# A change to a kernel

A Trainium2 kernel in raw Bass. Each change is traced through the code before it is run; then its result is given, and at the end why.

## The inputs

From the reference program:

~~~python
kernel_name = 'mk_macaron_d2_jaxref_r8_e0b0c8'
~~~

The reference program's inputs, by name, type and shape:

~~~text
L0_attn_x: float32 [4, 512, 128]
L0_attn_wq: float32 [128, 128]
L0_attn_wk: float32 [128, 128]
L0_attn_wv: float32 [128, 128]
L0_attn_out_w: float32 [128, 128]
L0_attn_out_b: float32 [128]
L0_ffn_q_node_w: float32 [15, 128]
L0_ffn_q_node_b: float32 [15]
L0_ffn_q_w1: float32 [16, 128, 64]
L0_ffn_q_b1: float32 [16, 64]
L0_ffn_q_w2: float32 [16, 64, 128]
L0_ffn_q_b2: float32 [16, 128]
L0_ffn_k_node_w: float32 [15, 128]
L0_ffn_k_node_b: float32 [15]
L0_ffn_k_w1: float32 [16, 128, 64]
L0_ffn_k_b1: float32 [16, 64]
L0_ffn_k_w2: float32 [16, 64, 128]
L0_ffn_k_b2: float32 [16, 128]
L0_ffn_v_node_w: float32 [15, 128]
L0_ffn_v_node_b: float32 [15]
L0_ffn_v_w1: float32 [16, 128, 64]
L0_ffn_v_b1: float32 [16, 64]
L0_ffn_v_w2: float32 [16, 64, 128]
L0_ffn_v_b2: float32 [16, 128]
L1_attn_norm_w: float32 [128]
L1_attn_W_in: float32 [128, 512]
L1_attn_conv_w: float32 [256, 4]
L1_attn_conv_b: float32 [256]
L1_attn_W_x: float32 [256, 96]
L1_attn_W_dt: float32 [64, 256]
L1_attn_b_dt: float32 [256]
L1_attn_A_log: float32 [256, 16]
L1_attn_D: float32 [256]
L1_attn_W_out: float32 [256, 128]
L1_ffn_gate_w: float32 [8, 128]
L1_ffn_gate_bias: float32 [8]
L1_ffn_w1: float32 [8, 256, 128]
L1_ffn_w2: float32 [8, 128, 256]
L1_ffn_w3: float32 [8, 256, 128]
L1_ffn_sw1: float32 [256, 128]
L1_ffn_sw2: float32 [128, 256]
L1_ffn_sw3: float32 [256, 128]
~~~

## The kernel

This version passes the check below. Parts that the changes do not touch are left out, as marked.

~~~python
from contextlib import ExitStack
import numpy as np
import concourse.bass as bass
from concourse import mybir
F32 = mybir.dt.float32
F32R = mybir.dt.float32r
BF16 = mybir.dt.bfloat16
ALU = mybir.AluOpType
ACT = mybir.ActivationFunctionType
AX_X = mybir.AxisListType.X
P = 128
T = 512
NT = T // P
BATCHES = 4
PAIRS = BATCHES // 2
LEAVES, LEAF_W, TREES = 16, 64, 3
M1 = LEAVES * LEAF_W // P
STEPS = TREES * M1
EXPERTS, MLPS = 8, 9
MSTEPS = MLPS * 2
HEADS, DH, SLOTS = 16, 8, 6
NSTATE, NHALF = 16, 2
EPS = 1e-5
LEAF_SCALE = float(np.float32(1.0) / np.sqrt(P).astype(np.float32))
HEAD_SCALE = float(1.0 / np.sqrt(np.float32(DH)))
LAYERS = ["ffn", "mha", "ffn", "moe", "mamba", "moe"]
UNITS = [(kind, batch) for kind in LAYERS for batch in range(2)]
COUNT = {kind: sum(1 for u in UNITS if u[0] == kind) for kind in LAYERS}
COUNT["unit"], COUNT["pair"] = len(UNITS), 1
PART_RUNS = [(0, 3, 0), (3, 2, 1), (5, 1, 2)]
QUADS = HEADS // 4
# ... lines 32 to 35 left out
def heads_plan():
# ... lines 37 to 41 left out
    for step in range(NS2):
        at = [int(early + rate * (step + n)) for n in range(2)]
        plan[step] = jobs[at[0]:at[1]]
        if step % STEPS_4 == 5 and step > STEPS_4:
            plan[step].append(("rows", step // STEPS_4 - 1))
    plan[NS2] = [("rows", QUADS - 1)]
    return plan
HEADS_PLAN = heads_plan()
RING_OF_4 = len(HEADS_PLAN[-1]) - 8
HEADS_JOBS = [job for step in sorted(HEADS_PLAN) for job in HEADS_PLAN[step]]
DVE_STAGES = {0: "stats", 2: "rows", 4: "rms", 6: "low", 8: "first", 10: "second", 12: "third",
              14: "fourth", 15: "ranks", 16: "combine", 17: "row"}
POOL_STAGES = {0: "guess", 3: "rms", 8: "exp 0", 9: "exp 1", 10: "exp 2", 11: "exp 3"}
ACT_STAGES = {5: "high", 8: "exp 0"}
PE_STAGES = {4: "turn", 7: "first", 9: "second", 11: "third", 13: "fourth", 18: "weights"}
HEAD_DVE_STAGES = {0: "stats", 2: "rows", 6: "low", 7: "first", 9: "second", 10: "third", 11: "fourth", 12: "k first",
                   14: "k second", 15: "k rest", 16: "k last"}
HEAD_ACT_STAGES = {5: "high", 10: "q 0", 11: "q 1", 12: "q 2", 15: "k 0", 16: "k 1", 17: "k 2"}
HEAD_PE_STAGES = {4: "turn", 7: "first", 9: "second", 12: "k first", 14: "k second"}
FFN_LAG = 7
MOE_LAG = 2
ATTEND_AT = {0: [("values", 0)], 1: [("score", 2), ("turn", 1)], 3: [("turn", 2), ("score", 3)],
             5: [("weigh", 0), ("weigh", 1), ("weigh", 2), ("turn", 3)], 7: [("weigh", 3)]}
EXPS = [f"exp {t}" for t in range(NT)]
HEAD_PARTS = [f"{side} {c}" for side in "qk" for c in range(3)]
HEAD_ROTATIONS = ["first", "second", "k first", "k second"]
HEAD_RESIDUALS = ["third", "fourth", "k rest", "k last"]
HEAD_LAG = 11
def stage_at(table, i, kind):
    late = ("turn", "high", "low")
    if kind == "mha" and table is not POOL_STAGES:
        for own, ahead in ((DVE_STAGES, HEAD_DVE_STAGES), (ACT_STAGES, HEAD_ACT_STAGES), (PE_STAGES, HEAD_PE_STAGES)):
            if table is own:
                return ahead.get(i)
    if kind == "mamba":
        kept = late + ("stats", "rows", "rms", "guess")
        table = {n + 2 * (name in late): name for n, name in table.items() if name in kept}
    return table.get(i)
MAX_ROW = SLOTS * DH
class Signal:
    def __init__(self, sem, kind, per, step=1):
        self.sem, self.kind, self.per, self.step = sem, kind, per, step
        self.made = 0
    def by(self, instruction):
        self.made += 1
        instruction.then_inc(self.sem, self.step)
    def at(self, k, i):
        assert 0 <= k * self.per + i and i < self.per and k < COUNT[self.kind]
        return (k * self.per + i + 1) * self.step
    def whole(self):
        assert self.made == self.per * COUNT[self.kind], (self.made, self.per, self.kind)
def program(nc, A, out):
    with ExitStack() as ctx:
        def sb(name, shape, dt=F32, stack=ctx):
            return stack.enter_context(nc.sbuf_tensor(name, shape, dt))
        def sem(name):
            return ctx.enter_context(nc.semaphore(name))
        bank = ctx.enter_context(nc.psum_tensor("bank", [P, 8, T], F32))
        fw1 = [sb(f"fw1_{s}", [P, TREES, M1 * P], F32R) for s in "hl"]
        fw2 = [sb(f"fw2_{s}", [P, TREES, M1, P], F32R) for s in "hl"]
        mw = [sb(f"mw_{s}", [P, MLPS, 6, P], F32R) for s in "hl"]
        aw = [sb(f"aw_{s}", [P, 5, P], F32R) for s in "hl"]
        win = [sb(f"win_{s}", [P, 4, P], F32R) for s in "hl"]
        rw = [sb(f"rw_{s}", [P, 96 + EXPERTS], F32R) for s in "hl"]
        biasw = sb("biasw", [P, TREES * (M1 * P + P)], BF16)
        b1w = biasw[:, 0:TREES * M1 * P].rearrange("p (t n) -> p t n", t=TREES)
        b2w = biasw[:, TREES * M1 * P:].rearrange("p (t n) -> p t n", t=TREES)
        owT = sb("owT", [P, P])
        out_b = sb("out_b", [P, P])
        half = sb("half", [P, NT, EXPERTS])
        euler = sb("euler", [P, NT, EXPERTS])
        wx = sb("wx", [P, NHALF, 96])
        wdt = sb("wdt", [64, NHALF, P])
# ... lines 115 to 120 left out
        amat = sb("amat", [P, NHALF, NSTATE])
        gate_b = sb("gate_b", [P, EXPERTS])
        tri = sb("tri", [P, EXPERTS, EXPERTS])
        ident = sb("ident", [P, P])
        cbf = sb("cbf", [P, 3, P], BF16)
# ... lines 126 to 128 left out
        X = sb("X", [P, 2, NT, P])
        xn = sb("xn", [P, 2, NT, P])
        xT = [sb(f"xT_{s}", [P, 2, T], F32R) for s in "hl"]
        R = sb("R", [P, 2, TREES, T], BF16)
        xm = [R[:, p, 0:2, :].rearrange("p a t -> p (a t)").bitcast(F32).rearrange("p (t d) -> p t d", t=NT)
              for p in range(2)]
        cmp = [R[:, p, 1:3, :].rearrange("p a t -> p (a t)").bitcast(F32)
               .rearrange("p (c t a b) -> p c t a b", c=2, t=NT, a=EXPERTS) for p in range(2)]
        dbit = sb("dbit", [96, T], BF16)
        st = sb("st", [P, NT, 6])
        mv = sb("mv", [P, NT, 2])
        small = sb("small", [P, 8, NT])
        preload, y0, ve, y2, rstd, gmax, gsum, grec = (small[:, i, :] for i in range(8))
        gbuf = sb("gbuf", [P, 8, NT, EXPERTS])
        glog, gexp, gsc, gbi, grank, gcmb, gr1, gr2 = (gbuf[:, i] for i in range(8))
        cparts = sb("cparts", [P, NT, 96], BF16)
        s = ExitStack()
        stage_fw1 = sb("stage_fw1", [P, TREES, M1 * P], F32, s)
        stage_fw2 = sb("stage_fw2", [P, TREES, M1, P], F32, s)
        stage_b = sb("stage_b", [P, TREES * (M1 * P + P)], F32, s)
        rest_b = sb("rest_b", [P, TREES * (M1 * P + P)], F32, s)
        stage_m8 = sb("stage_m8", [P, 6 * P], F32, s)
        s.close()
        stage_ma, stage_mb = stage_fw1[:].rearrange("p t n -> p (t n)"), stage_fw2[:].rearrange("p t m d -> p (t m d)")
        spare = R[:].rearrange("p a b t -> p (a b t)").bitcast(F32)
        stage_aw, stage_win, stage_rw = spare[:, 0:640], spare[:, 640:1152], spare[:, 1152:1152 + 96 + EXPERTS]
        mwf = [mw[c][:].rearrange("p e n d -> p (e n d)") for c in range(2)]
        HALF_MW = EXPERTS * 3 * P
        splits = [("fw1_in", [fw1[c][:].rearrange("p t n -> p (t n)") for c in range(2)],
                   stage_fw1[:].rearrange("p t n -> p (t n)")),
                  ("fw2_in", [fw2[c][:].rearrange("p t m d -> p (t m d)") for c in range(2)],
                   stage_fw2[:].rearrange("p t m d -> p (t m d)")),
                  ("small_in", [aw[c][:].rearrange("p n d -> p (n d)") for c in range(2)], stage_aw),
                  ("small_in", [win[c][:].rearrange("p n d -> p (n d)") for c in range(2)], stage_win),
                  ("small_in", [rw[c][:] for c in range(2)], stage_rw),
                  ("small_in", [mwf[c][:, 2 * HALF_MW:] for c in range(2)], stage_m8[:]),
                  ("mwa_in", [mwf[c][:, 0:HALF_MW] for c in range(2)], stage_ma),
                  ("mwb_in", [mwf[c][:, HALF_MW:2 * HALF_MW] for c in range(2)], stage_mb)]
        s = ExitStack()
        f_h = [sb(f"f_h{c}", [P, 4, T], F32R, s) for c in "hl"]
        f_q = [sb(f"f_q{c}", [P, T], F32R, s) for c in "hl"]
        f_k = [sb(f"f_k{c}", [P, T], F32R, s) for c in "hl"]
        f_vT = sb("f_vT", [P, T], F32, s)
        f_v = sb("f_v", [P, NT, P], F32, s)
        f_p = sb("f_p", [P, 2, T], F32, s)
        f_pT = sb("f_pT", [P, NT, T], F32, s)
        f_s = sb("f_s", [P, 5, NT], F32, s)
        s.close()
        s = ExitStack()
        m_sl = sb("m_sl", [P, 2, T], F32, s)
        m_t = sb("m_t", [P, 2, T], F32, s)
        m_h = sb("m_h", [P, 3, T], F32, s)
        m_hh = [sb(f"m_hh{c}", [P, 3, T], F32R, s) for c in "hl"]
        m_yT = sb("m_yT", [P, T], F32, s)
        s.close()
        s = ExitStack()
        a_q = sb("a_q", [P, HEADS // 2, T], BF16, s)
        a_k = sb("a_k", [P, HEADS, T], BF16, s)
        a_v = sb("a_v", [P, NT, HEADS, 32], F32, s)
        a_p = sb("a_p", [P, 4, 2, T], F32, s)
# ... lines 189 to 198 left out
        def a_rot(p):
            return [xn[:, b].rearrange("p t d -> p (t d)") for b in (p, 1 - p)]
# ... lines 201 to 212 left out
        n_bc = sb("n_bc", [96, T], BF16, s)
        n_r = sb("n_r", [96, T], F32, s)
        n_mid = sb("n_mid", [96, T], BF16, s)
        s.close()
        n_cv = n_cor = n_hc
        n_abs, n_u, n_ln, n_low, n_pos = n_db, n_h, n_da, n_cs, n_dtx
        stack_dram = nc.dram_tensor("stack_dram", [2, 2, P // 2, HEADS // 2, T], BF16, kind="Internal").ap()
        max_dram = nc.dram_tensor("max_dram", [QUADS, 12, T], BF16, kind="Internal").ap()
        signals = []
        def sig(name, kind, per, step=1):
            signals.append(Signal(sem(name), kind, per, step))
            return signals[-1]
        arrived = {name: sem(name) for name in ("fw1_in", "bias_in", "fw2_in", "small_in", "mwa_in", "mwb_in")}
        taps_done = sem("taps_done")
        rows_in = sem("rows_in")
        split_done = sem("split_done")
        setup_done = sem("setup_done")
        x_first = sem("x_first")
        x_last = sem("x_last")
        pair_done = sem("pair_done")
        low_done = sem("low_done")
        bias_act = sem("bias_act")
        bias_dve = sem("bias_dve")
        amat_done = sem("amat_done")
        unit_done = sem("unit_done")
# ... lines 238 to 261 left out
        f_lo = sig("f_lo", "ffn", STEPS)
        f_s2 = sig("f_s2", "ffn", STEPS)
        f_evh = sig("f_evh", "ffn", TREES)
        f_evl = sig("f_evl", "ffn", 2)
        f_vtr = sig("f_vtr", "ffn", 1)
        f_vok = sig("f_vok", "ffn", 1)
        f_sco = sig("f_sco", "ffn", NT)
        f_max = sig("f_max", "ffn", NT)
        f_prob = sig("f_prob", "ffn", NT)
        f_ptr = sig("f_ptr", "ffn", NT)
        f_pok = sig("f_pok", "ffn", NT)
        f_pv = sig("f_pv", "ffn", NT)
        m_a = sig("m_a", "moe", MSTEPS)
        m_b = sig("m_b", "moe", MSTEPS)
        m_cr = sig("m_cr", "moe", EXPERTS)
        m_silu = sig("m_silu", "moe", MSTEPS)
        m_ts = sig("m_ts", "moe", 2 * EXPERTS)
        m_hs = sig("m_hs", "moe", MSTEPS)
        m_hi = sig("m_hi", "moe", MSTEPS)
        m_lo = sig("m_lo", "moe", MSTEPS)
        m_s2 = sig("m_s2", "moe", MSTEPS)
        m_y = sig("m_y", "moe", 1)
        m_ytr = sig("m_ytr", "moe", 1)
        m_res = sig("m_res", "moe", 1)
        a_proj = sig("a_proj", "mha", 4)
# ... lines 287 to 290 left out
        a_res = sig("a_res", "mha", 4)
        a_fill = sig("a_fill", "pair", 3)
        a_vok = sig("a_vok", "mha", 1)
        a_wr = sig("a_wr", "mha", 12, 16)
        a_ldq = [sig(f"a_ldq_{n}", "mha", 1, 16) for n in range(2)]
        a_ldk = [sig(f"a_ldk_{n}", "mha", 2, 16) for n in range(2)]
        a_rld = sig("a_rld", "pair", 1, 16)
        a_s1 = sig("a_s1", "mha", QUADS * NS1)
        a_m1 = sig("a_m1", "mha", QUADS * NS1)
# ... lines 300 to 345 left out
        NU = len(UNITS)
        def runs_on(u):
            return UNITS[u] in (("ffn", 0), ("moe", 0))
        def done_before(u):
            return 4 * sum(not runs_on(v) for v in range(u))
        def unit_end(eng, j, u):
            if runs_on(u):
                return
            eng.drain().then_inc(unit_done, 1)
            if u < NU - 1:
                eng.wait_ge(unit_done, done_before(u + 1))
            else:
                eng.wait_ge(pair_done, j + 1)
        def job_bank(i):
            return (4, 5, 2, 3)[i % 4] if i < RING_OF_4 else 4 + i % 2
        def flat(ap):
            return ap.rearrange("p a b -> p (a b)")
# ... lines 363 to 365 left out
        NSMALL = 17
        @block.sync
        def _(sp):
            def load(dst, name, signal, part=slice(None)):
                sp.dma_start(dst, A[name][:, part] if name == "mw" else A[name]).then_inc(arrived[signal], 16)
            load(splits[0][2], "fw1", "fw1_in")
            load(stage_b[:], "bias", "bias_in")
            load(splits[1][2], "fw2", "fw2_in")
            small = [(stage_aw, "aw"), (stage_win, "win"), (stage_rw, "rw")] + \
                    [(t[:], name) for t, name in ((owT, "owT"), (wx, "wx"), (wdt, "wdt"), (wout, "wout"), (col, "col"),
                                                  (amat, "a_log"), (gate_b, "gate_b"), (tri, "tri"), (ident, "ident"),
                                                  (out_b, "out_b"), (cbf, "cbf"), (tree, "tree"), (pick, "pick"))]
            assert len(small) + 1 == NSMALL
            for dst, name in small:
                load(dst, name, "small_in")
            load(stage_m8[:], "mw", "small_in", slice(2 * HALF_MW, None))
            sp.dma_start(X[:, 0], A["x"][0].rearrange("t p d -> p t d")).then_inc(x_first, 16)
            sp.wait_ge(low_done, 1)
            load(stage_ma, "mw", "mwa_in", slice(0, HALF_MW))
            sp.wait_ge(low_done, 2)
            load(stage_mb, "mw", "mwb_in", slice(HALF_MW, 2 * HALF_MW))
            for side, name in enumerate(("q_rows", "k_rows")):
                for odd in range(2):
                    sp.dma_start(stack_dram[side, odd, MAX_ROW:], A[name][:, odd]).then_inc(rows_in, 16)
            sp.wait_ge(rows_in, 64)
            with sp.Fori(0, PAIRS) as j:
                sp.dma_start(X[:, 1], A["x"][bass.ds(j * 2 + 1, 1)].rearrange("o t p d -> p (o t) d")).then_inc(x_in, 16)
                for u, (kind, p) in enumerate(UNITS):
                    k = kth[u]
                    if kind == "mha":
                        if k % 2 == 0:
                            sp.wait_ge(unit_done, done_before(u))
                        else:
                            sp.wait_ge(a_s2.sem, a_s2.at(k - 1, NS2 - 1))
                        sp.wait_ge(a_wr.sem, a_wr.at(k, 11))
                        for n in range(2):
                            pairs = slice(4 * n, 4 * n + 4)
                            a_ldq[n].by(sp.dma_start(a_q[:, pairs], stack_dram[0].rearrange("o r h t -> (o r) h t")[:, pairs]))
                            for odd in range(2):
                                a_ldk[n].by(sp.dma_start(a_k[64 * odd:64 * odd + 64, 8 * n + odd:8 * n + 8:2],
                                                         stack_dram[1, odd][:, pairs]))
                        for quad in range(QUADS):
# ... lines 408 to 410 left out
                            for odd in range(2):
                                r = 64 * odd + MAX_ROW
                                a_mld[quad].by(sp.dma_start(a_q[r:r + 3, 2 * quad:2 * quad + 2],
                                                      max_dram[quad].rearrange("(c h o) t -> o c h t", c=3, o=2)[odd]))
                    if u + 1 < NU and UNITS[u + 1][0] == "mha":
                        k = kth[u + 1]
                        if k == 0:
                            sp.wait_ge(setup_done, 3)
                            a_rld.by(sp.dma_start(rope[:], A["rope"]))
                        for side in range(2):
# ... lines 421 to 441 left out
        def _(pool):
            pool.memset(half[:], -0.5)
            pool.memset(euler[:], float(np.exp(np.float32(1.0))))
            pool.memset(cparts[:], 0.0)
            pool.wait_ge(arrived["small_in"], 16 * NSMALL)
            for c in range(4):
                nc.gpsimd.tensor_scalar(taps[:, c, :], ident[:], conv_w[:, 1, c:c + 1], None, ALU.mult) \
                    .then_inc(taps_done, 1)
                pool.wait_ge(taps_done, c + 1)
            pool.drain().then_inc(setup_done, 1)
            pool.wait_ge(setup_done, 3)
            def prologue(u, stage):
                if u == NU:
# ... lines 455 to 467 left out
            def hand_over(u, i):
                if u + 1 < NU:
                    prologue(u + 1, stage_at(POOL_STAGES, i, UNITS[u + 1][0]))
# ... lines 471 to 512 left out
        def _(act):
            def arrival(signal):
                act.wait_ge(arrived[signal], 16 * (NSMALL if signal == "small_in" else 1))
            def bias_part(first, src):
                bias_rows = biasw[first:P]
                nc.scalar.activation(bias_rows, src[first:P], ACT.Copy).then_inc(bias_act, 1)
            for n, (signal, dst, src) in enumerate(splits):
                arrival(signal)
                nc.scalar.activation(dst[0], src, ACT.Copy).then_inc(split_done, 1)
                if n == 0:
                    arrival("bias_in")
                    bias_part(0, stage_b)
                if n == 1:
# ... lines 526 to 535 left out
            act.wait_ge(bias_act, 3)
            act.drain().then_inc(setup_done, 1)
            act.wait_ge(setup_done, 3)
            def prologue(j, u, stage):
                if u == NU:
# ... lines 541 to 543 left out
                if stage == "high":
                    act.wait_ge(g_tr.sem, g_tr.at(u, 0))
                    g_xh.by(act.activation(xT[0][:, p, :], bank[:, 7, :], ACT.Copy,
                                           scale=norm_w if kind == "mamba" else 1.0))
                if stage == "exp 0" and kind == "moe" and UNITS[u - 1][0] != "moe":
                    act.wait_ge(e_sub.sem, e_sub.at(k, 0))
                    for t in range(NT):
                        e_exp.by(act.activation(gexp[:, t], glog[:, t], ACT.Exp))
                if stage in HEAD_PARTS and kind == "mha":
                    side, c = divmod(HEAD_PARTS.index(stage), 3)
                    if c == 0:
                        act.wait_ge(a_rotd.sem, a_rotd.at(k, side))
                    else:
                        act.wait_ge(a_res.sem, a_res.at(k, 2 * side + c - 1))
                    if side == 1 and c == 0:
                        act.wait_ge(a_wr.sem, a_wr.at(k, 5))
                    a_prt.by(act.activation(a_parts[:, c, :], a_rot(p)[0], ACT.Copy))
            def ffn(j, u, k):
                p = UNITS[u][1]
                for i in range(STEPS + 1):
                    if i < STEPS:
                        act.wait_ge(f_s1.sem, f_s1.at(k, i))
                        if i >= 4 or p == 1:
                            act.wait_ge(f_s2.sem, f_s2.at(k, i - 4))
                        f_hi.by(act.activation(f_h[0][:, i % 4, :], bank[:, i % 3, :], ACT.Relu))
                    hand_over(j, u, i - FFN_LAG * p)
                    if p == 1:
                        if i in (2, 4):
                            copy_pT(j, k - 1, i // 2)
                            probs(j, k - 1, i // 2 + 1)
                        if i == 6:
                            copy_pT(j, k - 1, 3)
                    if i in (11, 19):
                        t = (11, 19).index(i)
                        act.wait_ge(f_s2.sem, f_s2.at(k, M1 * t + M1 - 1))
                        f_evh.by(act.activation((f_q, f_k)[t][0][:], bank[:, 3 + t, :], ACT.Copy))
                    if i in (21, 23):
                        probs(j, k, (i - 21) // 2)
                    if i == 23:
                        copy_pT(j, k, 0)
                act.wait_ge(f_s2.sem, f_s2.at(k, STEPS - 1))
                f_evh.by(act.activation(f_vT[:], bank[:, 3, :], ACT.Copy))
                if p == 0:
                    return
# ... lines 588 to 592 left out
            def probs(j, k, qt):
                act.wait_ge(f_max.sem, f_max.at(k, qt))
                if qt >= 2:
                    act.wait_ge(f_ptr.sem, f_ptr.at(k, qt - 2))
                f_prob.by(act.activation(f_p[:, qt % 2, :], bank[:, 5, :], ACT.Exp, bias=f_s[:, 1, qt:qt + 1],
                                         scale=LEAF_SCALE, accum_out=f_s[:, 2, qt:qt + 1]))
            def copy_pT(j, k, qt):
                act.wait_ge(f_ptr.sem, f_ptr.at(k, qt))
                f_pok.by(act.activation(f_pT[:, :, qt * P:(qt + 1) * P],
                                        bank[:, 6, :].rearrange("p (t q) -> p t q", t=NT), ACT.Copy))
            def moe(j, u, k):
                p = UNITS[u][1]
                for i in range(MSTEPS + 1):
                    if i < MSTEPS:
                        act.wait_ge(m_a.sem, m_a.at(k, i))
                        if i >= 2:
                            act.wait_ge(m_ts.sem, m_ts.at(k, i - 2))
                        elif p == 1:
                            act.wait_ge(m_hs.sem, m_hs.at(k, i - 2))
                        m_silu.by(act.activation(m_sl[:, i % 2, :], bank[:, i % 2, :], ACT.Silu))
                    if i >= 1:
                        act.wait_ge(m_hs.sem, m_hs.at(k, i - 1))
                        if i - 1 >= 3 or p == 1:
                            act.wait_ge(m_s2.sem, m_s2.at(k, i - 4))
                        m_hi.by(act.activation(m_hh[0][:, (i - 1) % 3, :], m_h[:, (i - 1) % 3, :], ACT.Copy))
                    hand_over(j, u, i - MOE_LAG * p)
                act.wait_ge(m_s2.sem, m_s2.at(k, MSTEPS - 1))
                m_y.by(act.activation(m_yT[:], bank[:, 6, :], ACT.Copy))
# ... lines 621 to 641 left out
            def max_rows(k, quad):
                act.wait_ge(a_mtr.sem, a_mtr.at(k, quad))
                if quad >= 1:
                    act.wait_ge(a_mwr.sem, a_mwr.at(k, quad - 1))
                b = job_bank(HEADS_JOBS.index(("turn", quad)))
                a_mok.by(act.activation(a_mT, bank[0:12, b, 0:T // 2].bitcast(BF16), ACT.Copy))
            def heads_out(k, g):
                act.wait_ge(a_pv.sem, a_pv.at(k, NT * g + NT - 1))
                if g >= 1:
                    act.wait_ge(a_otr.sem, a_otr.at(k, g - 1))
                a_osb.by(act.activation(a_o[:], bank[:, 6, :], ACT.Copy))
# ... lines 653 to 690 left out
            def hand_over(j, u, i):
                if u + 1 < NU:
                    prologue(j, u + 1, stage_at(ACT_STAGES, i, UNITS[u + 1][0]))
# ... lines 694 to 700 left out
        def _(dve):
            V = nc.vector
            for n, (_, dst, src) in enumerate(splits):
                dve.wait_ge(split_done, n + 1)
                V.tensor_tensor(dst[1], src, dst[0].bitcast(F32), ALU.subtract).then_inc(low_done, 1)
                if n == 0:
                    dve.wait_ge(bias_act, 1)
                    V.tensor_tensor(rest_b[64:128, :], stage_b[64:128, :], biasw[64:128, :], ALU.subtract) \
                        .then_inc(bias_dve, 1)
                if n == 1:
                    dve.wait_ge(bias_act, 2)
                    V.tensor_tensor(rest_b[96:128, :], rest_b[96:128, :], biasw[96:128, :], ALU.subtract) \
                        .then_inc(bias_dve, 1)
            dve.wait_ge(low_done, len(splits))
            dve.wait_ge(bias_dve, 2)
            V.memset(ve, 1.0).then_inc(setup_done, 1)
            dve.wait_ge(setup_done, 3)
            steps = [0]
            def step(j, ins):
                steps[0] += 1
                ins.then_inc(dve_step, 1)
                dve.wait_ge(dve_step, steps[0])
            def newton(j):
                step(j, V.tensor_tensor(y2, y0, y0, ALU.mult))
                step(j, V.tensor_tensor(y2, y2, ve, ALU.mult))
                step(j, V.tensor_scalar(y2, y2, -0.5, 1.5, ALU.mult, ALU.add))
                step(j, V.tensor_tensor(rstd, y2, y0, ALU.mult))
            def stats(j, src):
                for t in range(NT):
                    ins = V.bn_stats(st[:, t, :], src[:, t, :])
                step(j, ins)
                for t in range(NT):
                    ins = V.bn_aggr(mv[:, t, :], st[:, t, :])
                step(j, ins)
            def prologue(j, u, stage):
# ... lines 736 to 778 left out
                if kind == "mha":
                    if stage in HEAD_ROTATIONS:
                        rotate(j, k, p, *divmod(HEAD_ROTATIONS.index(stage), 2))
                    if stage in HEAD_RESIDUALS:
                        residual(k, p, *divmod(HEAD_RESIDUALS.index(stage), 2))
                if kind == "moe":
                    if stage == "first":
                        dve.wait_ge(e_log.sem, e_log.at(k, 0))
                        raw = bank[:, 7, 0:NT * EXPERTS].rearrange("p (t e) -> p t e", t=NT)
                        step(j, V.tensor_reduce(gmax, raw, AX_X, ALU.max))
                        e_sub.by(V.tensor_tensor(glog, raw, per_token(gmax), ALU.subtract))
                    if stage == "fourth":
                        dve.wait_ge(e_exp.sem, e_exp.at(k, NT - 1))
# ... lines 792 to 799 left out
            def per_token(v):
                return v.unsqueeze(2).to_broadcast([P, NT, EXPERTS])
            def scores(j):
                step(j, V.tensor_reduce(gsum, gexp, AX_X, ALU.add))
                step(j, V.reciprocal(grec, gsum))
                step(j, V.tensor_tensor(gsc, gexp, per_token(grec), ALU.mult))
                step(j, V.tensor_tensor(gbi, gsc, gate_b[:].unsqueeze(1).to_broadcast([P, NT, EXPERTS]), ALU.add))
            def ranks(j, cmp):
                full = [P, NT, EXPERTS, EXPERTS]
                other = gbi.unsqueeze(2).to_broadcast(full)
                own = gbi.unsqueeze(3).to_broadcast(full)
                V.tensor_tensor(cmp[:, 0], other, own, ALU.is_gt)
                step(j, V.tensor_tensor(cmp[:, 1], other, own, ALU.is_equal))
                step(j, V.tensor_tensor(cmp[:, 1], cmp[:, 1], tri[:].unsqueeze(1).to_broadcast(full), ALU.mult))
                step(j, V.tensor_tensor(cmp[:, 0], cmp[:, 0], cmp[:, 1], ALU.add))
                step(j, V.tensor_reduce(grank, cmp[:, 0], AX_X, ALU.add))
            def combine(j):
                step(j, V.scalar_tensor_tensor(gcmb, grank, 1.5, gsc, ALU.is_lt, ALU.mult))
                step(j, V.tensor_copy(cparts[:, :, 0:8], gcmb))
                step(j, V.tensor_tensor(gr1, gcmb, cparts[:, :, 0:8], ALU.subtract))
                step(j, V.tensor_copy(cparts[:, :, 32:40], gr1))
                step(j, V.tensor_tensor(gr2, gr1, cparts[:, :, 32:40], ALU.subtract))
                e_prt.by(V.tensor_copy(cparts[:, :, 64:72], gr2))
            def add_rows(j, p, src, scale=1.0):
                return V.scalar_tensor_tensor(flat(X[:, p]), src, scale, flat(X[:, p]), ALU.mult, ALU.add)
            def ffn(j, u, k, p):
                for i in range(STEPS):
                    dve.wait_ge(f_hi.sem, f_hi.at(k, i))
                    f_lo.by(V.scalar_tensor_tensor(f_h[1][:, i % 4, :], bank[:, i % 3, :], 0.0,
                                                   f_h[0][:, i % 4, :].bitcast(F32), ALU.max, ALU.subtract))
                    if p == 1:
                        if i == 0:
                            rows_of_v(k - 1)
                        if i in (1, 3):
                            score_max(j, k - 1, 2 + i // 2)
                        if i == 7:
                            weighted(j, k - 1, 0)
                    hand_over(j, u, i - FFN_LAG * p)
                    if i in (11, 19):
                        t = (11, 19).index(i)
                        dve.wait_ge(f_evh.sem, f_evh.at(k, t))
                        f_evl.by(V.tensor_tensor((f_q, f_k)[t][1][:], bank[:, 3 + t, :], (f_q, f_k)[t][0][:].bitcast(F32),
                                                 ALU.subtract))
                    if i in (20, 22):
                        score_max(j, k, (i - 20) // 2)
# ... lines 845 to 851 left out
            def rows_of_v(k):
                dve.wait_ge(f_vtr.sem, f_vtr.at(k, 0))
                f_vok.by(V.tensor_copy(f_v[:], bank[:, 3, :].rearrange("p (t d) -> p t d", t=NT)))
            def weighted(j, k, p):
                dve.wait_ge(f_prob.sem, f_prob.at(k, 3))
                step(j, V.reciprocal(f_s[:, 3, :], f_s[:, 2, :]))
                step(j, V.tensor_scalar(f_s[:, 4, :], f_s[:, 3, :], 0.5, None, ALU.mult))
                dve.wait_ge(f_pv.sem, f_pv.at(k, NT - 1))
                for qt in range(NT):
                    ins = V.scalar_tensor_tensor(X[:, p, qt, :], bank[:, 4, qt * P:(qt + 1) * P], f_s[:, 4, qt:qt + 1],
                                                 X[:, p, qt, :], ALU.mult, ALU.add)
                step(j, ins)
            def score_max(j, k, qt):
                dve.wait_ge(f_sco.sem, f_sco.at(k, qt))
                step(j, V.tensor_reduce(f_s[:, 0, qt:qt + 1], bank[:, 5, :], AX_X, ALU.max))
                f_max.by(V.tensor_scalar(f_s[:, 1, qt:qt + 1], f_s[:, 0, qt:qt + 1], -LEAF_SCALE, None, ALU.mult))
            def moe(j, u, k, p):
                for i in range(MSTEPS):
                    e = i // 2
                    dve.wait_ge(m_b.sem, m_b.at(k, i))
                    dve.wait_ge(m_silu.sem, m_silu.at(k, i))
                    if i >= 3 or p == 1:
                        dve.wait_ge(m_lo.sem, m_lo.at(k, i - 3))
                    if e < EXPERTS:
                        m_ts.by(V.tensor_tensor(m_t[:, i % 2, :], m_sl[:, i % 2, :], bank[:, 2 + i % 2, :], ALU.mult))
                        dve.wait_ge(m_ts.sem, m_ts.at(k, i))
                        dve.wait_ge(m_cr.sem, m_cr.at(k, e))
                        m_hs.by(V.tensor_tensor(m_h[:, i % 3, :], m_t[:, i % 2, :], bank[:, 4 + e % 2, :], ALU.mult))
                    else:
                        m_hs.by(V.tensor_tensor(m_h[:, i % 3, :], m_sl[:, i % 2, :], bank[:, 2 + i % 2, :], ALU.mult))
                    if i == 1 and p == 1:
                        mixed(j, k - 1, 0)
                    hand_over(j, u, i - MOE_LAG * p)
                if p == 1:
                    mixed(j, k, p)
            def mixed(j, k, p):
                dve.wait_ge(m_ytr.sem, m_ytr.at(k, 0))
                m_res.by(add_rows(j, p, bank[:, 7, :], 0.5))
                dve.wait_ge(m_res.sem, m_res.at(k, 0))
# ... lines 891 to 908 left out
            def normalise(j, k, g):
                dve.wait_ge(a_otr.sem, a_otr.at(k, g))
                if g >= 1:
                    dve.wait_ge(a_norm.sem, a_norm.at(k, g - 1))
                src = bank[:, job_bank(HEADS_JOBS.index(("rows", g))), :].rearrange("p (t c w) -> p t c w", t=NT, c=4)
                step(j, V.reciprocal(a_rec[:], src[:, :, :, DH]))
                a_norm.by(V.tensor_tensor(a_rows[:, :, 32 * g:32 * g + 32].rearrange("p t (c d) -> p t c d", d=DH),
                                          src[:, :, :, 0:DH], a_rec[:].unsqueeze(3).to_broadcast([P, NT, 4, DH]),
                                          ALU.mult))
            def rotate(j, k, p, side, c):
                dve.wait_ge(a_rld.sem, a_rld.at(0, 0))
                dve.wait_ge(a_proj.sem, a_proj.at(k, 2 * side + c))
                if side == 1:
                    dve.wait_ge(a_prt.sem, a_prt.at(k, 2))
                full, other = a_rot(p)
                a_took.by(V.scalar_tensor_tensor((full, other)[c], bank[:, 7, :], HEAD_SCALE if side == 0 else 1.0,
                                                 rope[:, c, :], ALU.mult, ALU.mult))
                if c == 1:
                    dve.wait_ge(a_took.sem, a_took.at(k, 2 * side + 1))
                    a_rotd.by(V.tensor_tensor(full, full, other, ALU.add))
            def residual(k, p, side, c):
                dve.wait_ge(a_prt.sem, a_prt.at(k, 3 * side + c))
                a_res.by(V.tensor_tensor(a_rot(p)[0], a_rot(p)[0], a_parts[:, c, :], ALU.subtract))
            def head_job(j, k, job, n):
                if job == "rows":
                    normalise(j, k, n)
                if job == "slot":
                    quad, (qt, h0, nh) = n // NS1, SLOTS_4[n % NS1]
                    w = (qt + 1) * P
                    dve.wait_ge(a_s1.sem, a_s1.at(k, n))
                    src = bank[:, job_bank(HEADS_JOBS.index((job, n))), 0:nh * w].rearrange("p (h w) -> p h w", w=w)
                    a_m1.by(V.tensor_reduce(a_mx[:, quad, qt, h0:h0 + nh], src, AX_X, ALU.max, negate=True))
                    if n % NS1 == NS1 - 1:
                        max_parts(j, k, quad)
            def max_parts(j, k, quad):
                dve.wait_ge(a_m1.sem, a_m1.at(k, quad * NS1 + NS1 - 1))
                step(j, V.tensor_copy(a_mp[:, quad, :, 0, :], a_mx[:, quad]))
                step(j, V.tensor_tensor(a_mr[:], a_mx[:, quad], a_mp[:, quad, :, 0, :], ALU.subtract))
                step(j, V.tensor_copy(a_mp[:, quad, :, 1, :], a_mr[:]))
                step(j, V.tensor_tensor(a_mx[:, quad], a_mr[:], a_mp[:, quad, :, 1, :], ALU.subtract))
                a_mpt.by(V.tensor_copy(a_mp[:, quad, :, 2, :], a_mx[:, quad]))
# ... lines 950 to 1008 left out
            def hand_over(j, u, i):
                if u + 1 < NU:
                    prologue(j, u + 1, stage_at(DVE_STAGES, i, UNITS[u + 1][0]))
# ... lines 1012 to 1019 left out
        def _(pe):
            mm = nc.tensor.matmul
            pe.wait_ge(setup_done, 3)
            def product(dst, w, x, start=True, stop=True):
                mm(dst, w[0], x[0], start=start, stop=False)
                mm(dst, w[0], x[1], start=False, stop=False)
                return mm(dst, w[1], x[0], start=False, stop=stop)
            def xs(p):
                return [xT[0][:, p, :], xT[1][:, p, :]]
            def rows(dst, src, idn):
                for t in range(NT):
                    ins = nc.tensor.transpose(dst(t), src(t), idn)
                return ins
            def back(b, src):
                return rows(lambda t: bank[:, b, t * P:(t + 1) * P], lambda t: src[:, t * P:(t + 1) * P], ident[:])
# ... lines 1035 to 1073 left out
            def ready(j, u):
                kind, p = UNITS[u]
                pe.wait_ge(g_xl.sem, g_xl.at(u, 0))
            def ffn(j, u, k, p):
# ... lines 1078 to 1080 left out
                for i in range(STEPS + 2):
# ... lines 1082 to 1088 left out
                    if i >= 2:
# ... lines 1090 to 1093 left out
                        if i2 == 2 * M1:
                            pe.wait_ge(f_evl.sem, f_evl.at(k, 0))
                        if i2 == 0 and p == 1:
                            pe.wait_ge(f_vok.sem, f_vok.at(k - 1, 0))
                        if m == 0:
                            mm(acc, b2w[:, t, :], R[:, p, t, :], start=True, stop=False)
                        f_s2.by(product(acc, [fw2[c][:, t, m, :] for c in range(2)],
                                        [f_h[c][:, i2 % 4, :] for c in range(2)], start=False, stop=m == M1 - 1))
                    if p == 1 and i < FFN_LAG + 1:
                        attend(j, k - 1, ATTEND_AT.get(i, ()))
                    hand_over(j, u, i - FFN_LAG * p)
# ... lines 1105 to 1110 left out
            def attend(j, k, items):
                for what, qt in items:
                    if what == "values":
                        pe.wait_ge(f_evh.sem, f_evh.at(k, 2))
                        f_vtr.by(back(3, f_vT))
                    else:
                        {"score": score, "turn": turn, "weigh": weigh}[what](j, k, qt)
            def score(j, k, qt):
                if qt == 0:
                    pe.wait_ge(f_evl.sem, f_evl.at(k, 1))
                else:
                    pe.wait_ge(f_prob.sem, f_prob.at(k, qt - 1))
                f_sco.by(product(bank[:, 5, :], [f_q[c][:, qt * P:(qt + 1) * P] for c in range(2)],
                                 [f_k[c][:] for c in range(2)]))
            def turn(j, k, qt):
                pe.wait_ge(f_prob.sem, f_prob.at(k, qt))
                if qt:
                    pe.wait_ge(f_pok.sem, f_pok.at(k, qt - 1))
                f_ptr.by(rows(lambda t: bank[:, 6, t * P:(t + 1) * P],
                              lambda t: f_p[:, qt % 2, t * P:(t + 1) * P], ident[:]))
            def weigh(j, k, qt):
                pe.wait_ge(f_pok.sem, f_pok.at(k, qt))
                pe.wait_ge(f_vok.sem, f_vok.at(k, 0))
                for kt in range(NT):
                    ins = mm(bank[:, 4, qt * P:(qt + 1) * P], f_pT[:, kt, qt * P:(qt + 1) * P], f_v[:, kt, :],
                             start=kt == 0, stop=kt == NT - 1)
                f_pv.by(ins)
            def moe(j, u, k, p):
                x = xs(p)
                ready(j, u)
                for i in range(MSTEPS + 3):
                    if i < MSTEPS:
                        e, m = divmod(i, 2)
                        if i >= 2:
                            pe.wait_ge(m_ts.sem, m_ts.at(k, i - 2))
                        elif p == 1:
                            pe.wait_ge(m_hs.sem, m_hs.at(k, i - 2))
                        m_a.by(product(bank[:, i % 2, :], [mw[c][:, e, m, :] for c in range(2)], x))
                        m_b.by(product(bank[:, 2 + i % 2, :], [mw[c][:, e, 2 + m, :] for c in range(2)], x))
                        if m == 0 and e < EXPERTS:
                            if e == 0:
                                pe.wait_ge(e_row.sem, e_row.at(k, 0))
                            if e >= 2:
                                pe.wait_ge(m_hs.sem, m_hs.at(k, i - 3))
                            m_cr.by(mm(bank[:, 4 + e % 2, :], pick[:, e:e + 1].to_broadcast([96, P]), R[0:96, p, 0, :],
                                       start=True, stop=True))
                    if i >= 3:
                        i2 = i - 3
                        e, m = divmod(i2, 2)
                        pe.wait_ge(m_lo.sem, m_lo.at(k, i2))
                        if i2 == 0 and p == 1:
                            pe.wait_ge(m_y.sem, m_y.at(k - 1, 0))
                        m_s2.by(product(bank[:, 6, :], [mw[c][:, e, 4 + m, :] for c in range(2)],
                                        [m_hh[c][:, i2 % 3, :] for c in range(2)], start=i2 == 0, stop=i2 == MSTEPS - 1))
                    hand_over(j, u, i - MOE_LAG * p)
                    if i == 1 and p == 1:
                        rows_of_y(k - 1)
                if p == 1:
                    rows_of_y(k)
            def rows_of_y(k):
                pe.wait_ge(m_y.sem, m_y.at(k, 0))
                m_ytr.by(back(7, m_yT))
# ... lines 1173 to 1225 left out
            def rows_of_half(k, n):
                pe.wait_ge(a_ldq[n].sem, a_ldq[n].at(k, 0))
                pe.wait_ge(a_ldk[n].sem, a_ldk[n].at(k, 1))
            def bank_free(k, i):
                if i < RING_OF_4:
                    i -= 2
                if i >= 2:
                    job, n = HEADS_JOBS[i - 2]
                    signal = {"slot": a_m1, "turn": a_mok, "rows": a_norm}[job]
                    pe.wait_ge(signal.sem, signal.at(k, n))
# ... lines 1236 to 1300 left out
            def hand_over(j, u, i):
                if u + 1 < NU:
                    prologue(j, u + 1, stage_at(PE_STAGES, i, UNITS[u + 1][0]))
# ... lines 1304 to 1348 left out
    def parts(v):
        got = []
        for _ in range(3):
            got.append(v.astype(bf).astype(f))
            v = v - got[-1]
        return got
# ... lines 1355 to 1365 left out
    def by_parity(rows):
        return rows.reshape(16, HEADS // 2, 2, T).transpose(0, 2, 1, 3).astype(bf)
# ... lines 1368 to 1374 left out
    def zeros(*shape):
        return np.zeros(shape, f)
# ... lines 1377 to 1393 left out
    mw = zeros(P, MLPS, 6, P)
# ... lines 1395 to 1411 left out
    for at, name in ((13, "conv_b"), (15, "b_dt"), (17, "D")):
        col[:, at:at + 2] = a[f"L1_attn_{name}"].reshape(NHALF, P).T
    d["gate_b"] = np.broadcast_to(a["L1_ffn_gate_bias"], (P, EXPERTS))
    d.update(fw1=fw1.reshape(P, -1), fw2=fw2.reshape(P, -1), bias=bias, rw=rw, col=col, mw=mw.reshape(P, -1))
    d["aw"], d["win"] = d["aw"].reshape(P, -1), d["win"].reshape(P, -1)
    return d
def kernel(**inputs):
# ... lines 1419 to 1424 left out
    for name, a in layouts({n: _np.asarray(v) for n, v in inputs.items()}).items():
        a = _np.ascontiguousarray(a)
        arrays[f"in_{name}_dram"] = a
        args[name] = nc.dram_tensor(f"in_{name}_dram", a.shape, _mybir.dt.from_np(a.dtype), kind="ExternalInput").ap()
    out = nc.dram_tensor("out_dram", (BATCHES, NT, P, P), F32, kind="ExternalOutput").ap()
# ... lines 1430 to 1433 left out
~~~

## The check

Each version is built for the chip and then run in the instruction-level simulator with its race detector on. The run must end, and the outputs must be finite and agree with the reference within bounds. A version can fail by a data race, a semaphore race, a deadlock, NaN or inf, wrong values, a read of memory that it has not written, or a refusal by the build. The simulator fills memory that was never written with NaN and refuses most reads of bytes that still belong to an earlier tile. The race detector takes semaphore waits and drains, with what follows from them, as order. Queue order serves between TensorE's matmuls and transposes, except in the row-tile case below; on another engine it does not order a compute instruction's write after an earlier compute instruction's read, whatever the distance. It also counts as data races, when nothing orders them, two engines on one PSUM bank and 32-partition quadrant, reads included; two matmuls from different row tiles of one tiling mode into one bank and quadrant; and two Pool instructions in which different Q7 cores both read or both write the same 16 partitions, the cores being counted from each operand's start partition. A wait on an engine's compute instruction covers its earlier compute instructions. Most reads of SBUF or PSUM bytes last written under another tensor's name are refused, padding included.

## Change 1, to the kernel above

~~~diff
--- before.py
+++ after.py
@@ -59,6 +59,7 @@
 HEAD_ACT_STAGES = {5: "high", 10: "q 0", 11: "q 1", 12: "q 2", 15: "k 0", 16: "k 1", 17: "k 2"}
 HEAD_PE_STAGES = {4: "turn", 7: "first", 9: "second", 12: "k first", 14: "k second"}
 FFN_LAG = 7
+SPLIT_AT = (0, list(range(8, 24, 2))[:EXPERTS])
 MOE_LAG = 2
 ATTEND_AT = {0: [("values", 0)], 1: [("score", 2), ("turn", 1)], 3: [("turn", 2), ("score", 3)],
              5: [("weigh", 0), ("weigh", 1), ("weigh", 2), ("turn", 3)], 7: [("weigh", 3)]}
@@ -149,11 +150,10 @@
         rest_b = sb("rest_b", [P, TREES * (M1 * P + P)], F32, s)
         stage_m8 = sb("stage_m8", [P, 6 * P], F32, s)
         s.close()
-        stage_ma, stage_mb = stage_fw1[:].rearrange("p t n -> p (t n)"), stage_fw2[:].rearrange("p t m d -> p (t m d)")
         spare = R[:].rearrange("p a b t -> p (a b t)").bitcast(F32)
         stage_aw, stage_win, stage_rw = spare[:, 0:640], spare[:, 640:1152], spare[:, 1152:1152 + 96 + EXPERTS]
         mwf = [mw[c][:].rearrange("p e n d -> p (e n d)") for c in range(2)]
-        HALF_MW = EXPERTS * 3 * P
+        ROUTED = EXPERTS * 6 * P
         splits = [("fw1_in", [fw1[c][:].rearrange("p t n -> p (t n)") for c in range(2)],
                    stage_fw1[:].rearrange("p t n -> p (t n)")),
                   ("fw2_in", [fw2[c][:].rearrange("p t m d -> p (t m d)") for c in range(2)],
@@ -161,9 +161,7 @@
                   ("small_in", [aw[c][:].rearrange("p n d -> p (n d)") for c in range(2)], stage_aw),
                   ("small_in", [win[c][:].rearrange("p n d -> p (n d)") for c in range(2)], stage_win),
                   ("small_in", [rw[c][:] for c in range(2)], stage_rw),
-                  ("small_in", [mwf[c][:, 2 * HALF_MW:] for c in range(2)], stage_m8[:]),
-                  ("mwa_in", [mwf[c][:, 0:HALF_MW] for c in range(2)], stage_ma),
-                  ("mwb_in", [mwf[c][:, HALF_MW:2 * HALF_MW] for c in range(2)], stage_mb)]
+                  ("small_in", [mwf[c][:, ROUTED:] for c in range(2)], stage_m8[:])]
         s = ExitStack()
         f_h = [sb(f"f_h{c}", [P, 4, T], F32R, s) for c in "hl"]
         f_q = [sb(f"f_q{c}", [P, T], F32R, s) for c in "hl"]
@@ -173,6 +171,7 @@
         f_p = sb("f_p", [P, 2, T], F32, s)
         f_pT = sb("f_pT", [P, NT, T], F32, s)
         f_s = sb("f_s", [P, 5, NT], F32, s)
+        w_stage = sb("w_stage", [P, 2, 6 * P], F32, s)
         s.close()
         s = ExitStack()
         m_sl = sb("m_sl", [P, 2, T], F32, s)
@@ -222,7 +221,7 @@
         def sig(name, kind, per, step=1):
             signals.append(Signal(sem(name), kind, per, step))
             return signals[-1]
-        arrived = {name: sem(name) for name in ("fw1_in", "bias_in", "fw2_in", "small_in", "mwa_in", "mwb_in")}
+        arrived = {name: sem(name) for name in ("fw1_in", "bias_in", "fw2_in", "small_in")}
         taps_done = sem("taps_done")
         rows_in = sem("rows_in")
         split_done = sem("split_done")
@@ -271,6 +270,9 @@
         f_ptr = sig("f_ptr", "ffn", NT)
         f_pok = sig("f_pok", "ffn", NT)
         f_pv = sig("f_pv", "ffn", NT)
+        w_in = [sig(f"w_in_{n}", "pair", EXPERTS // 2, 16) for n in range(2)]
+        w_hi = sig("w_hi", "pair", EXPERTS)
+        w_lo = sig("w_lo", "pair", EXPERTS)
         m_a = sig("m_a", "moe", MSTEPS)
         m_b = sig("m_b", "moe", MSTEPS)
         m_cr = sig("m_cr", "moe", EXPERTS)
@@ -378,18 +380,19 @@
             assert len(small) + 1 == NSMALL
             for dst, name in small:
                 load(dst, name, "small_in")
-            load(stage_m8[:], "mw", "small_in", slice(2 * HALF_MW, None))
+            load(stage_m8[:], "mw", "small_in", slice(ROUTED, None))
             sp.dma_start(X[:, 0], A["x"][0].rearrange("t p d -> p t d")).then_inc(x_first, 16)
-            sp.wait_ge(low_done, 1)
-            load(stage_ma, "mw", "mwa_in", slice(0, HALF_MW))
-            sp.wait_ge(low_done, 2)
-            load(stage_mb, "mw", "mwb_in", slice(HALF_MW, 2 * HALF_MW))
             for side, name in enumerate(("q_rows", "k_rows")):
                 for odd in range(2):
                     sp.dma_start(stack_dram[side, odd, MAX_ROW:], A[name][:, odd]).then_inc(rows_in, 16)
             sp.wait_ge(rows_in, 64)
             with sp.Fori(0, PAIRS) as j:
                 sp.dma_start(X[:, 1], A["x"][bass.ds(j * 2 + 1, 1)].rearrange("o t p d -> p (o t) d")).then_inc(x_in, 16)
+                sp.wait_ge(setup_done, 3)
+                for e in range(EXPERTS):
+                    if e >= 2:
+                        sp.wait_ge(w_lo.sem, w_lo.at(0, e - 2))
+                    w_in[e % 2].by(sp.dma_start(w_stage[:, e % 2], A["mw"][:, e * 6 * P:(e + 1) * 6 * P]))
                 for u, (kind, p) in enumerate(UNITS):
                     k = kth[u]
                     if kind == "mha":
@@ -566,6 +569,10 @@
                         if i >= 4 or p == 1:
                             act.wait_ge(f_s2.sem, f_s2.at(k, i - 4))
                         f_hi.by(act.activation(f_h[0][:, i % 4, :], bank[:, i % 3, :], ACT.Relu))
+                    if k == SPLIT_AT[0] and i in SPLIT_AT[1]:
+                        e = SPLIT_AT[1].index(i)
+                        act.wait_ge(w_in[e % 2].sem, w_in[e % 2].at(0, e // 2))
+                        w_hi.by(act.activation(mwf[0][:, e * 6 * P:(e + 1) * 6 * P], w_stage[:, e % 2], ACT.Copy))
                     hand_over(j, u, i - FFN_LAG * p)
                     if p == 1:
                         if i in (2, 4):
@@ -827,6 +834,11 @@
                     dve.wait_ge(f_hi.sem, f_hi.at(k, i))
                     f_lo.by(V.scalar_tensor_tensor(f_h[1][:, i % 4, :], bank[:, i % 3, :], 0.0,
                                                    f_h[0][:, i % 4, :].bitcast(F32), ALU.max, ALU.subtract))
+                    if k == SPLIT_AT[0] and i - 1 in SPLIT_AT[1]:
+                        e = SPLIT_AT[1].index(i - 1)
+                        dve.wait_ge(w_hi.sem, w_hi.at(0, e))
+                        w_lo.by(V.tensor_tensor(mwf[1][:, e * 6 * P:(e + 1) * 6 * P], w_stage[:, e % 2],
+                                                mwf[0][:, e * 6 * P:(e + 1) * 6 * P].bitcast(F32), ALU.subtract))
                     if p == 1:
                         if i == 0:
                             rows_of_v(k - 1)
@@ -1138,6 +1150,8 @@
             def moe(j, u, k, p):
                 x = xs(p)
                 ready(j, u)
+                if k == 0:
+                    pe.wait_ge(w_lo.sem, w_lo.at(0, EXPERTS - 1))
                 for i in range(MSTEPS + 3):
                     if i < MSTEPS:
                         e, m = divmod(i, 2)
~~~

### Trace

1. Hunks in order.
   - `SPLIT_AT` is added: (0, [8,10,...,22]).
   - `stage_ma`/`stage_mb` are dropped, and `HALF_MW` becomes `ROUTED`.
   - `splits` loses its last two rows.
   - `w_stage` [P,2,768] F32 joins the `f_` stack.
   - Semaphores `mwa_in`, `mwb_in` go; `w_in_0`, `w_in_1`, `w_hi`, `w_lo` come.
   - SP loses two `low_done` waits and two loads, and gains eight loads per pair.
   - ACT `ffn` gains the copy into `mwf[0]`.
   - DVE `ffn` gains the subtract into `mwf[1]`.
   - PE `moe` gains a wait on `w_lo`.

2. Index coverage. `mw` has 9*6*128 = 6912 columns. `ROUTED` = 8*768 = 6144, the same number as the old 2*HALF_MW = 2*3072. Columns 6144..6911 come from `stage_m8` (768 wide). Experts 0..7 cover 0..6143 in slices of 768. Every column of both halves has a writer.

3. Signal counts. `w_in[n]` is of kind pair with per = 4. The loop e=0..7 gives each parity four increments of 16, so `made` is 4. On ACT, STEPS = 24 and i runs 0..24. The list has eight members, the last 22, and k==0 holds for one ffn unit, so `w_hi` is made 8 times. On DVE, i-1 in the list means i = 9,11,...,23; `range(24)` includes 23, so `w_lo` is also made 8 times. The `at` asserts hold: k=0 < 1, e//2 ≤ 3 < 4, and `w_lo.at(0, 7)` = 8.

4. Memory of `w_stage`. The `f_` stack before it, per partition: f_h 16384, f_q 4096, f_k 4096, f_vT 2048, f_v 2048, f_p 4096, f_pT 8192, f_s 80, in all 41040. `w_stage` takes about 41040..47184. The setup stack is fw1 12288, fw2 12288, stage_b 13824, rest_b 13824, stage_m8 3072, in all 55296. The peak does not grow from this tensor, so space is no concern. The bytes lie inside `rest_b` (38400..52224).

5. Does the first DMA hit a live `rest_b`? SP does `sp.wait_ge(setup_done, 3)` before the loads. ACT increments it by a drain after `act.wait_ge(bias_act, 3)`. DVE increments it after `dve.wait_ge(low_done, len(splits))` and `dve.wait_ge(bias_dve, 2)`. Pool adds the third. Three increments from three engines need all of them, so every reader and writer of `rest_b` is finished. `len(splits)` is now 6, matching six `low_done` increments, and the bias branches at the printed n==0 and n==1 still run.

6. Does something of the `mha` stack use those bytes while `ffn` 0 runs? The suspect is `rope`: its load waits only for `setup_done`, so it may be early. The `a_` stack starts a_q 8192, a_k 16384 (to 24576), a_v 8192 (to 32768), a_p 16384 (to 49152). The whole of `w_stage` falls within `a_p`; anything allocated later in that stack starts at 49152 or above. `rope` is also issued at u=1, after SP has passed the eight loads. Its declaration is left out, but in this stack it could not come before `a_p`.

7. Who writes `a_p` after `w_stage` is read? That is attention work of unit 2. Unit 1 is `("ffn", 1)`, which `runs_on` does not exempt, so `unit_end` drains each engine and waits for `unit_done`. The last DVE read of `w_stage` is at i=23 of unit 0, far before that drain. Prologue pieces of unit 2 in unit 1 write `a_parts` and the `xn` views; `a_parts` is not one of the four tensors that reach those bytes first.

8. The slot ring. e=0 and e=1 load at once, into slots 0 and 1, on different semaphores. For e=2 SP waits `w_lo` ≥ 1. DVE made that increment after `dve.wait_ge(w_hi.sem, w_hi.at(0, 0))`, so the ACT read of slot 0 and the DVE read are both done. e=5 waits for `w_lo` ≥ 4 and refills slot 1, whose last user was e=3. e=7 waits for ≥ 6, and its previous user was e=5. Each slot is free when refilled.

9. Is a `w_in` count ambiguous? The Trainium skill's DMA page warns that two DMAs in flight on one semaphore can fill each other's count. The load of e+2 on the same semaphore is issued only after `w_lo` of e, which follows the ACT wait for the full 16*(e//2+1). One DMA is in flight per semaphore, so the warning does not bite.

10. Does DVE see the DMA data? It waits `w_hi`, and ACT's copy waited for the full `w_in`. The order follows through, and `mwf[0]` is complete by the same increment. The DVE operands are two SBUF inputs from partition 0 and an F32R output, shapes [P,768] all round. The ACT copy is SBUF F32 to F32R, the form the old splits used on these tensors' other slices. Both are engine-legal.

11. Deadlock check. ACT at i=8 issues `f_hi` 8, then waits `w_in[0]` ≥ 16, which needs only setup. Middle trip, e=4: ACT at i=16 needs the load issued after `w_lo` ≥ 3, produced by DVE at i=13. DVE at 13 needs `f_hi` 13 and `w_hi` of e=2 (ACT at i=12), both earlier on ACT. Last, e=7: ACT at 22 needs `w_lo` 6 from DVE at i=19, which needs `f_hi` 19 and `w_hi` of e=5 at ACT i=18. Every dependency points backwards. PE can run ahead only as its own waits permit and adds nothing to the ring.

12. Does SP's stay in the expert loop starve someone? SP remains there until `w_lo` reaches 6, at DVE i=19 of unit 0. X[:, 0] was loaded before the loop, and X[:, 1] is issued before the expert loads, so the prologue of unit 1 has its data. Later SP work shown belongs to u ≥ 1. How X[:, 0] of pair 1 arrives is partly in lines left out; no printed wait of unit 0 needs a later SP action.

13. Pair 1. The weights are reloaded and rewritten. The earlier PE reads of `mw` in the last `moe` unit precede PE's `eng.drain().then_inc(unit_done, 1)`, after which ACT and DVE pass `eng.wait_ge(pair_done, j + 1)`. Old `a_` and `n_` users of the bytes are drained too. The clearing of signals and SP's wait there are left out; the new semaphores are made by `sig`, so they sit in `signals` with the others. ACT, DVE and PE complete their waits on them before those drains.

14. PE. `moe` with k==0 waits `w_lo` ≥ 8 before its first product. Since `w_lo` e follows `w_hi` e, both halves of experts 0..7 are visible. Later `moe` units are after it on the same queue. Expert 8 was split in setup, before `setup_done`.

15. Weighing. The removed `low_done` waits guarded only `stage_ma`/`stage_mb`, which are gone. The riskiest access is the SP write into `w_stage`, over former `rest_b` and `a_p` bytes and over its own slots. It is closed by `sp.wait_ge(setup_done, 3)`, `sp.wait_ge(w_lo.sem, w_lo.at(0, e - 2))` and the end-of-pair drains. The residue is the unseen reset code and unseen `mha` buffers. The forecast is that the version passes.

Verdict before the run: it passes the check (chance of passing: 88 in 100).

### Result

The version passed the check.

## Why change 1 passed

A near version failed with a data race:

~~~text
RaceCondition: Single-core race (core 0)
WRITE(w_stage) without proper synchronization with prior op READ(rest_b) which is Activation instruction #4, but this WRITE is only synchronized with Activation instructions through #0. The current op is SDMA packets on HWDGE queue of SP (qSPDynamicHW) engines 0,1,2,3,4,5,6,7,8,9,10,11,12,13,14,15 (#26 on engine 0).
Prior Instruction I-726 : ACT Activation wait:S[bias_dve]>=1 out=[dt.bfloat16@biasw_set+221184:[[3456, 64], [1, 3456]]] in=[dt.float32@rest_b_set+221184:[[3456, 64], [1, 3456]], 0, 1, 0] func=ActivationFunctionType.Copy  update:S[bias_act]++1
[cut]
~~~

From that version to this one:

~~~diff
--- before.py
+++ after.py
@@ -60,5 +60,5 @@
 HEAD_PE_STAGES = {4: "turn", 7: "first", 9: "second", 12: "k first", 14: "k second"}
 FFN_LAG = 7
-SPLIT_AT = (1, list(range(8, 24, 2))[:EXPERTS])
+SPLIT_AT = (0, list(range(8, 24, 2))[:EXPERTS])
 MOE_LAG = 2
 ATTEND_AT = {0: [("values", 0)], 1: [("score", 2), ("turn", 1)], 3: [("turn", 2), ("score", 3)],
@@ -389,4 +389,5 @@
             with sp.Fori(0, PAIRS) as j:
                 sp.dma_start(X[:, 1], A["x"][bass.ds(j * 2 + 1, 1)].rearrange("o t p d -> p (o t) d")).then_inc(x_in, 16)
+                sp.wait_ge(setup_done, 3)
                 for e in range(EXPERTS):
                     if e >= 2:
~~~

`w_stage` takes bytes 41040 to 47184 of each partition if tensors are packed in printed order. Setup's `rest_b` holds 38400 to 52224. SP loads `w_stage` straight after setup, so the easiest break is a DMA landing while setup still reads `rest_b`.

`sp.wait_ge(setup_done, 3)` prevents this. ACT adds its increment after `act.wait_ge(bias_act, 3)` and a drain, DVE adds its own after its waits on `low_done` and `bias_dve`, and Pool adds the third.

The near version lacks that wait. Its message names this pair: WRITE(w_stage) against the ACT read of `rest_b` that waits `bias_dve` >= 1, with SP synchronised only through Activation #0. SP's `rows_in` wait covers only its own DMAs. The deciding rule, from the message and the check, is that bytes another engine has used need an order from semaphore waits or drains before they are reused, whatever name they bear.

The near version also had `SPLIT_AT` at unit 1. There DVE would reach the first rotation at i = 14, waiting on `a_rld`. SP issues that load only after `w_lo` reaches 6, and DVE has made 3 by then: a likely deadlock, not run. Splitting in unit 0 avoids it.

Inside the ring, `sp.wait_ge(w_lo.sem, w_lo.at(0, e - 2))` frees each slot.

On a chip. No chip run of this version is shown, and a pass in the simulator leaves that open.

The trace in hindsight. The forecast was right. Steps 4 and 5 decided it, placing `w_stage` over `rest_b` and closing the overlap with `setup_done`; steps 8, 9 and 11 close the ring, and their counts hold on recount. Step 12 clears unit 0 but does not say why the unit matters: in unit 1 the `a_rld` load would be held behind the ring. Step 13 rests on left-out reset code and on SP's unseen wait between pairs; the pass settles that doubt for the simulator. Step 6 rests on the unseen declaration of `rope`; the pass settles it likewise.

To carry over. When a new DMA target reuses bytes of setup staging, check that the issuing queue itself waits for the last setup reader. If that queue also loops on a compute signal, check that no later load of its own is needed before the loop can end.
